# A change to a kernel

A Trainium2 kernel in raw Bass. Each change is traced through the code before it is run; then its result is given, and at the end why.

## The inputs

From the reference program:

~~~python
kernel_name = 'mk_adaln_d2_jaxref_r4_3f2461'
~~~

The reference program's inputs, by name, type and shape:

~~~text
L0_attn_query: float32 [8, 512, 256]
L0_attn_W_Q: float32 [16, 256, 1]
L0_attn_W_K: float32 [16, 256, 1]
L0_attn_W_V: float32 [16, 256, 64]
L0_attn_W_O: float32 [256, 64, 16]
L0_ffn_router_w: float32 [256, 4]
L0_ffn_router_b: float32 [4]
L0_ffn_w1: float32 [4, 256, 1024]
L0_ffn_w3: float32 [4, 256, 1024]
L0_ffn_w2: float32 [4, 1024, 256]
L0_c: float32 [8, 256]
L0_wmod: float32 [256, 1536]
L1_attn_w_qkvw: float32 [256, 1024]
L1_attn_w_out: float32 [256, 256]
L1_ffn_Wr: float32 [256, 8]
L1_ffn_br: float32 [8]
L1_ffn_W1: float32 [8, 256, 1024]
L1_ffn_W2: float32 [8, 1024, 256]
L1_c: float32 [8, 256]
L1_wmod: float32 [256, 1536]
~~~

## The kernel

This version passes the check below. Parts that the changes do not touch are left out, as marked.

~~~python
import math
import concourse.bass as bass
from concourse import mybir
fp32 = mybir.dt.float32
i32 = mybir.dt.int32
f16 = mybir.dt.float16
ALU = mybir.AluOpType
ACT = mybir.ActivationFunctionType
AX = mybir.AxisListType
B, S, D = 8, 512, 256
T = B * S
NT = T // 128
PI = math.pi
BIGW = 39680
class Sem:
    def __init__(self, sem):
        self.sem, self.n = sem, 0
    def up(self, by):
        self.n += by
        return (self, self.n)
class Queue:
    def __init__(self, name):
        self.name, self.items, self.done, self.seen = name, [], None, {}
    def wait(self, *tokens):
        most = {}
        def collect(ts):
            for t in ts:
                if isinstance(t, list):
                    collect(t)
                elif t is not None:
                    most[t[0]] = max(most.get(t[0], 0), t[1])
        collect(tokens)
        for sem, n in most.items():
            if self.seen.get(sem, 0) < n:
                self.seen[sem] = n
                self.items.append(lambda e, s=sem.sem, n=n: e.wait_ge(s, n))
    def __call__(self, f, *after, mark=True):
        self.wait(*after)
        if not mark:
            self.items.append(f)
            return None
        t = self.done.up(1)
        self.items.append(lambda e, f=f, s=t[0].sem: f(e).then_inc(s, 1))
        return t
    def dma(self, sem, out, in_, *after):
        self.wait(*after)
        t = sem.up(16)
        self.items.append(lambda e: e.dma_start(out, in_).then_inc(sem.sem, 16))
        return t
    def scatter(self, sem, out, idx, in_, *after):
        self.wait(*after)
        t = sem.up(16)
        self.items.append(lambda e: e.indirect_dma_start(
            out, bass.IndirectOffsetOnAxis(idx, 0), in_, None).then_inc(sem.sem, 16))
        return t
    def gather(self, sem, out, in_, idx, *after):
        self.wait(*after)
        t = sem.up(16)
        self.items.append(lambda e: e.indirect_dma_start(
            out, None, in_, bass.IndirectOffsetOnAxis(idx, 0)).then_inc(sem.sem, 16))
        return t
    def play(self, e):
        for f in self.items:
            f(e)
class Ring:
    def __init__(self, bufs):
        self.bufs, self.free, self.i = bufs, [[] for _ in bufs], -1
    def next(self):
        self.i = (self.i + 1) % len(self.bufs)
        free, self.free[self.i] = self.free[self.i], []
        return self.bufs[self.i], free, self.free[self.i]
def program(nc, x_in, wqk_in, wv_in, wo_in, rw_in, rb_in, w1_in, w3_in, w2_in, c0_in, m0_in,
# ... lines 73 to 75 left out
    with ctx:
        def sb(name, shape, dt=fp32):
            return ctx.enter_context(nc.sbuf_tensor(name, shape, dt))
        def sem(name):
            return Sem(ctx.enter_context(nc.semaphore(name)))
        X = sb("X", [128, NT, D])
        BIG = sb("BIG", [128, BIGW])
# ... lines 83 to 90 left out
        MOD = sb("MOD", [8, 2, 6 * D])
# ... lines 92 to 99 left out
        ps = [ctx.enter_context(nc.psum_tensor(f"ps{i}", [128, 512], fp32)) for i in range(8)]
        def dram(name, shape, dt=fp32):
            return nc.dram_tensor(name, shape, dt, kind="Internal").ap()
        def shaped(v, shape):
            if len(shape) == 1:
                return v
            names = "abcdef"[:len(shape)]
            return v.rearrange(f"p ({' '.join(names)}) -> p {' '.join(names)}",
                               **{k: s for k, s in zip(names[1:], shape[1:])})
        def view(off, *shape, dt=None, parts=128):
            n = math.prod(shape)
            words = n // 2 if dt == f16 else n
            assert off + words <= BIGW, (off, shape)
            v = BIG[0:parts, off:off + words]
            return shaped(v.bitcast(dt) if dt is not None else v, shape)
        class Area:
            def __init__(self, start):
                self.at = start
            def __call__(self, *shape, dt=None, parts=128):
                v = view(self.at, *shape, dt=dt, parts=parts)
                n = math.prod(shape)
                self.at += (n + 1) // 2 if dt == f16 else n
                return v
            def ring(self, n, *shape, dt=None):
                return Ring([self(*shape, dt=dt) for _ in range(n)])
            def pair(self, *shape):
                return self(*shape, dt=f16), self(*shape, dt=f16)
            def pairs(self, n, *shape):
                return Ring([self.pair(*shape) for _ in range(n)])
        pe, dve, act, pool, sp = (Queue(n) for n in ("pe", "dve", "act", "pool", "sp"))
        def phase_sems(n):
            for q in (pe, dve, act, pool):
                q.done = sem(f"{q.name}_{n}")
        def now(*queues):
            return [(q.done, q.done.n) for q in (queues or (pe, dve, act, pool)) if q.done.n]
        def mm(out, lhsT, rhs, start, stop, *after, mark=False):
            return pe(lambda e: e.matmul(out, lhsT, rhs, start=start, stop=stop, skip_group_check=True),
                      *after, mark=mark)
        def mm3(out, lhs, rhs, start, stop, *after, mark=False):
            mm(out, lhs[0], rhs[0], start, False, *after)
            mm(out, lhs[0], rhs[1], False, False)
            return mm(out, lhs[1], rhs[0], False, stop, mark=mark)
        def tp(out, in_, *after, mark=False, n=128):
            return pe(lambda e: e.transpose(out, in_, ident[0:n, 0:n]), *after, mark=mark)
        def tp16(out, in_, *after, mark=False):
            return pe(lambda e: e.transpose(out, in_, ident16[:, :]), *after, mark=mark)
        def copy(q, out, in_, *after):
            if q is act:
                return act(lambda e: e.activation(out, in_, ACT.Copy), *after)
            return q(lambda e: e.tensor_copy(out, in_), *after)
        def tt(q, out, a, b, op, *after):
            return q(lambda e: e.tensor_tensor(out, a, b, op), *after)
        def split(pair, src, q_lo, *after):
            h = copy(act, pair[0], src, *after)
            return [h, tt(q_lo, pair[1], src, pair[0], ALU.subtract, h)]
        def bank(i, *shape, dt=None):
            n = math.prod(shape)
            if dt == f16:
                return shaped(ps[i][:, 0:n // 2].bitcast(f16), shape)
            return shaped(ps[i][:, 0:n], shape)
        def bc(ap, axis, n):
            a = ap.unsqueeze(axis)
            shape = list(a.shape)
            shape[axis] = n
            return a.broadcast_to(shape)
        def pipeline(n, stages, begin=0, end=None):
            steps = n + len(stages) - 1
            for t in range(begin, steps if end is None else min(end, steps)):
                for s in reversed(range(len(stages))):
                    if 0 <= t - s < n:
                        stages[s](t - s)
# ... lines 171 to 175 left out
        area = Area(22912)
        WM = area(2, 2, 6 * D)
        CS = area(2, D, parts=8)
        cT = area(2, 2, 8)
        GT = area(2, 2, D, parts=8)
# ... lines 181 to 184 left out
        def load_x(i):
            xt.append(sp.dma(l_x[i], X[:, 8 * i:8 * i + 8, :], xv[:, 8 * i:8 * i + 8, :]))
# ... lines 187 to 200 left out
        def affine(ap, cmp, fill, base, pattern, cm, *after):
            return pool(lambda e: e.affine_select(out=ap, in_=ap, compare_op=cmp, fill=fill, base=base,
                                                  pattern=pattern, channel_multiplier=cm), *after)
        def iota(ap, pattern, base=0, cm=0, *after):
            return pool(lambda e: e.iota(ap, pattern, base=base, channel_multiplier=cm,
                                         allow_small_or_imprecise_dtypes=True), *after)
# ... lines 207 to 218 left out
        for l in range(2):
            for k in range(2):
                t_tp = tp(pT[:, l, k, :], CS[:, l, k * 128:(k + 1) * 128], t_silu, t_id, mark=True, n=8)
        t_cT = copy(dve, cT, pT, t_tp)
        modt, t_mods, t_row = [], [], [None] * 3
        def mod_columns(l):
            pc = bank(4, 4, 8)
            for blk in range(4):
                for k in range(2):
                    t_m = mm(pc[:, blk, :], WM[:, l, k, 128 * blk:128 * blk + 128], cT[:, l, k, :],
                             k == 0, k == 1, t_cT, t_wm[l], modt, mark=(k == 1))
            a = copy(dve, modT[:, l, :, :], pc, t_m)
            modt.append(dve(lambda e: e.tensor_scalar(modT[:, l, 2:4, :], modT[:, l, 2:4, :], 1.0, None, ALU.add), a))
        def mod_rows(l, j):
            for k in range(2):
                t_m = mm(ps[1 + j][0:8, :], cT[:, l, k, :], WM[:, l, k, 512 * j:512 * j + 512],
                         k == 0, k == 1, t_cT, t_wm[l], t_row[j], mark=(k == 1))
            t_row[j] = copy(dve, MOD[:, l, 512 * j:512 * j + 512], ps[1 + j][0:8, :], t_m)
        gview = MOD.rearrange("b l (u v d) -> b l u v d", u=2, v=3)[:, :, :, 2, :]
        cview = MOD.rearrange("b l (u v d) -> b l u v d", u=2, v=3)[:, :, :, 1, :]
        def mod_gates(l):
            g = gview[:, l]
            t1 = dve(lambda e: e.tensor_scalar(GT[:, l], g, -1.0, None, ALU.mult), t_row)
            t1 = tt(dve, GT[:, l], GT[:, l], g, ALU.max, t1)
            t1 = dve(lambda e: e.tensor_scalar(GT[:, l], GT[:, l], 0.25, None, ALU.max), t1)
            t2 = dve(lambda e: e.tensor_scalar(g, g, 0.0, 2.0, ALU.is_ge, ALU.mult), t1)
            t2 = dve(lambda e: e.scalar_tensor_tensor(out=g, in0=g, scalar=-1.0, in1=GT[:, l],
                                                      op0=ALU.add, op1=ALU.mult), t2)
            t_mods.append(dve(lambda e: e.tensor_scalar(cview[:, l], cview[:, l], 1.0, None, ALU.add), t2))
        bn_last = [None] * 4
        def tile_stats(i, *ready):
            r = i % 4
            a = dve(lambda e: e.bn_stats(bnst[:, r, :], X[:, i, :]), bn_last[r], *ready)
            bn_last[r] = dve(lambda e: e.bn_aggr(stat[:, i, :], bnst[:, r, :]), a)
            return bn_last[r]
        def rstd_of(i, j, *ready):
            a = dve(lambda e: e.tensor_scalar(rstd[:, i:j], stat[:, i:j, 1], 1e-5, None, ALU.add), *ready)
            a = act(lambda e: e.activation(rstd[:, i:j], rstd[:, i:j], ACT.Sqrt), a)
            return dve(lambda e: e.reciprocal(rstd[:, i:j], rstd[:, i:j]), a)
        def xnorm(dst, i, *after):
            return dve(lambda e: e.tensor_scalar(dst, X[:, i, :], stat[:, i, 0:1], rstd[:, i:i + 1],
                                                 ALU.subtract, ALU.mult), *after)
        def settled(i, y, t_rstd):
            a = tile_stats(i, y)
            if i % 8 == 7:
                t_rstd.append(rstd_of(i - 7, i + 1, a))
        def norm_T(l, place, rings, banks, t_stats, tiles, ends):
            xn_ring, v_ring = rings
            got = {}
            def first(n):
                xn, free, users = xn_ring.next()
                got[n] = xn, xnorm(xn, tiles[n], t_stats(tiles[n]), free), users
            def second(n):
                xn, a, users = got[n]
                bk, bfree, busers = banks.next()
                for k in range(2):
                    m = tp(bk[:, k * 128:(k + 1) * 128], xn[:, k * 128:(k + 1) * 128], a, bfree, mark=(k == 1))
                users.append(m)
                got[n] = bk, m, busers
            def third(n):
                bk, m, busers = got[n]
                b = tiles[n] // 4
                v, vfree, vusers = v_ring.next()
                a = []
                for k in range(2):
                    src, add, by = bk[:, k * 128:(k + 1) * 128], modT[:, l, k, b:b + 1], modT[:, l, 2 + k, b:b + 1]
                    if n % 2:
                        a.append(dve(lambda e, k=k, src=src, add=add, by=by: e.tensor_scalar(
                            v[:, k, :], src, by, add, ALU.mult, ALU.add), m, modt[l], vfree))
                    else:
                        a.append(act(lambda e, k=k, src=src, add=add, by=by: e.activation(
                            v[:, k, :], src, ACT.Identity, bias=add, scale=by), m, modt[l], vfree))
                busers.extend(a)
                got[n] = v, a, vusers
            def fourth(n):
                v, a, vusers = got.pop(n)
                hi, lo, src = place(n, v)
                a = copy(act, hi, src, a)
                a = tt(pool, lo, src, hi, ALU.subtract, a)
                vusers.append(a)
                ends.append(a)
            return [first, second, third, fourth]
        def gates(l, which, bk, b, *after):
            return mm(bk[:, 0:256], sel[0:8, b, :], MOD[0:8, l, (2 + 3 * which) * D:(3 + 3 * which) * D],
                      True, True, t_mods[l], t_sel, *after, mark=True)
        def slab_list(l):
            E, ins = ((4, ((w1_in, 2), (w3_in, 2), (w2_in, 8))), (8, ((v1_in, 2), (v2_in, 8))))[l]
            return [(x, n, w[x].rearrange("(k p) n -> p k n", p=128), k) for x in range(E) for n, (w, k) in enumerate(ins)]
        WD = [dram("WD0", [128, 4 * 3 * 4096], f16), dram("WD1", [128, 8 * 2 * 4096], f16)]
# ... lines 308 to 310 left out
        def converter(l, stage, halves, q_lo):
# ... lines 312 to 314 left out
            def load(c):
                x, n, src, k, hf = todo[c]
                st, free, users = stage.next()
                got[c] = st, sp.dma(st_sem[c % 2], shaped(st, (k // 2, 2048 // k)),
                                    src[:, hf * k // 2:(hf + 1) * k // 2, :], free), users
            def step(c):
                if c == 0:
                    load(0)
                if c + 1 < len(todo):
                    load(c + 1)
                x, n, src, k, hf = todo[c]
                st, a, users = got.pop(c)
                pr, pfree, pusers = halves.next()
                s_ = split(pr, st, q_lo, a, pfree)
                users.extend(s_)
                for m in range(2):
                    at = (x * 2 * nslab + m * nslab + n) * 2048 + hf * 1024
                    pusers.append(sp.dma(sv_sem[c % 2], WD[l][:, at:at + 1024], pr[m], s_))
            return [lambda c=c: step(c) for c in range(len(todo))]
        area = Area(0)
        hTh, hTl = area.pair(2, T)
        QC = area(NT, 32)
        QS = area(NT, 32)
        TH = area(NT, 32)
        DN = TH[:, 0:16, :].rearrange("p a b -> p (a b)").rearrange("p (t n) -> p t n", n=16)
        D2 = TH[:, 16:32, :].rearrange("p a b -> p (a b)").rearrange("p (t n) -> p t n", n=16)
        Wqk, Wv, Wo = area.pair(2, 32), area.pair(2, 1024), area.pair(8, D)
        stage = area.ring(2, 1024)
        halves = area.pairs(2, 1024)
        xnr, vr0 = area.ring(3, D), area.ring(2, 2, 128)
        GB = area(8, D)
        lap = area.at
        assert lap <= 22912, lap
        ts = []
        def x_stats(q4):
            for i in range(8 * q4, 8 * q4 + 8):
                a = tile_stats(i, xt[i // 8])
            ts.append(rstd_of(8 * q4, 8 * q4 + 8, a))
# ... lines 353 to 356 left out
        def weight(pair, a, b):
            t_w.extend(split([w.rearrange("p a b -> p (a b)") for w in pair], wst[:, a:b], dve, t_lw))
        tr = Ring([ps[6], ps[7]])
        t_hT = []
        stages = norm_T(0, lambda n, v: (hTh[:, :, n * 128:(n + 1) * 128], hTl[:, :, n * 128:(n + 1) * 128], v),
                        (xnr, vr0), tr, lambda i: ts[i // 8], range(NT), t_hT)
        qkp = [bank(i, 16, 32) for i in (0, 5)]
        t_qks = []
        def hT_of(i, k):
            return hTh[:, k, i * 128:(i + 1) * 128], hTl[:, k, i * 128:(i + 1) * 128]
        def qk_of(i):
            for k in range(2):
                m = mm3(qkp[i // 16][:, i % 16, :], hT_of(i, k), (Wqk[0][:, k, :], Wqk[1][:, k, :]),
                        k == 0, k == 1, t_hT[i], t_w, t_cT, mark=(k == 1))
            t_qks.append(m)
        grb = Ring([ps[1], ps[2], ps[3]])
        def gate_rows(b):
            bk, bfree, busers = grb.next()
            a = copy(dve, GB[:, b, :], bk[:, 0:256], gates(0, 0, bk, b, t_row, bfree))
            busers.append(a)
            t_gbs.append(a)
# ... lines 378 to 394 left out
        area = Area(lap)
        KVF = area.ring(2, 2, 1024)
        KVP = area.pairs(3, 2, 1024)
        cks = view(area.at, 2, 2, NT, 16, dt=f16)
        TM = area.ring(2, 2, 1024)
        HT = area.pairs(2, 8, 128)
        YG = Ring(xnr.bufs[0:2])
# ... lines 402 to 406 left out
        vr.free = [list(modt), list(t_th)]
        tr2 = tr
        t_kv0 = now(pe, dve, act, pool)
        def heads_of(ap, n=8):
            return ap.rearrange("p (h e) -> p h e", e=64)
# ... lines 412 to 510 left out
        got = l0_out(*late)
        settled(late[0], l0_proj(late[0], *got), t_x)
        t_conv = [[(s_, s_.n) for s_ in sv_sem]]
        def moe(l, E, CH, w_rt, b_rt, gated, ready, t_x, t_wd, outs, beside):
            NS = CH * NT + E - 1
            nslab = 3 if gated else 2
            span = 2 * nslab * 2048
            HB = dram(f"HB{l}", [T, 2 * D], f16)
            YT = dram(f"YT{l}", [(CH * NT + NS) * 128, D])
            area = Area(E * span // 2)
            SL = [area(NT) for c in range(CH)]
            GV = [area(NT) for c in range(CH)]
# ... lines 523 to 528 left out
            RW = area.pair(2, E)
            RB = area(E)
# ... lines 531 to 533 left out
            LG = area(NT, E)
            HR = area.ring(4, D)
            HP = area.ring(4, 2, D, dt=f16)
            HTR = area.ring(2, 4, 128, dt=f16)
# ... lines 538 to 547 left out
            def weights_in(i):
                n = E * span // 32
                t_ew.append(sp.dma(l_ew, BIG16[:, i * n:(i + 1) * n], WD[l][:, i * n:(i + 1) * n], ready, t_wd))
            def rows_T(src, *after):
                bk, bfree, busers = trb.next()
                b16 = shaped(bk[:, 0:256].bitcast(f16), (4, 128))
                for k in range(4):
                    m = tp16(b16[:, k, :], src[:, k * 128:(k + 1) * 128], *after, bfree, mark=(k == 3))
                return b16, m, busers
            got, t_lg = {}, []
            def scale_rows(b):
                sc, sfree, susers = scb.next()
                got[f"sc{b}"] = sc, susers, mm(sc[:, :], sel[0:8, b, :], MOD[0:8, l, 3 * D:5 * D], True, True,
                                               t_mods[l], t_sel, sfree, mark=True)
# ... lines 562 to 574 left out
            def h_split(i):
                h, a, husers = got[i]
                hp, pfree, pusers = HP.next()
                s_ = split((hp[:, 0, :], hp[:, 1, :]), h, pool, a, pfree)
                husers.extend(s_)
                flat = hp.rearrange("p a b -> p (a b)")
                pusers.append(sp.dma(l_hb[i % 4], HBv[:, i, :], flat, s_))
                if i >= 8:
                    weights_in(i - 8)
                got[i] = flat, s_, pusers
            def h_turn(i):
                flat, s_, pusers = got[i]
                b16, m, busers = rows_T(flat, s_)
                pusers.append(m)
                got[i] = b16, m, busers
            def h_copy(i):
                b16, m, busers = got[i]
                ht, tfree, tusers = HTR.next()
                a = copy(act, ht, b16, m, tfree)
                busers.append(a)
                got[i] = ht, a, tusers
            def logits(i):
                ht, a, tusers = got.pop(i)
                for k in range(2):
                    m = mm3(lgp[:, i, :], (ht[:, k, :], ht[:, 2 + k, :]), [w[:, k, :] for w in RW], k == 0, k == 1,
                            a, t_rw, everything, mark=(k == 1))
                tusers.append(m)
                t_lg.append(m)
# ... lines 603 to 611 left out
            AL = area(NT, E, dt=f16)
            OH = [area(NT, E) for _ in range(CH)]
# ... lines 614 to 661 left out
            PS_ = area(NT, E)
# ... lines 663 to 672 left out
            if l:
                dve.wait(now(pe, act, pool), t_hb)
            cmp_ = lap(NS, E)
            cur = tt(dve, cmp_, bc(ends_, 1, NS), bc(it128, 2, E), ALU.is_le, cur, t_it)
# ... lines 677 to 681 left out
            G = 8
# ... lines 683 to 720 left out
            HIN = area.ring(3, 2 * D, dt=f16)
            HTT = area.ring(2, 4, 128, dt=f16)
            UP = area.ring(2, 1024)
            UPT = area.pairs(1 if l else 2, 8, 128)
            YO = area.ring(2, D)
# ... lines 726 to 728 left out
            for q in (act, dve, pe, pool, sp):
                q.wait(everything, t_hb)
            wide = Ring([ps[0], ps[1], ps[2], ps[3]])
            trb = Ring([ps[6], ps[7]])
# ... lines 733 to 736 left out
            def reg(j):
                def f(e):
                    regs.pop(j - 3, None)
                    regs[j] = e.value_load(ei[0:1, j:j + 1], min_val=0, max_val=(E - 1) * span)
                pe.wait(t_ei, t_ew[-1])
                pe.items.append(f)
            def mm_w(out, lhs, j, at, n, start, stop, *after, mark=False):
                for p, (m, w) in enumerate(((0, 0), (0, 1), (1, 0))):
                    r = pe(lambda e, m=m, w=w, p=p: e.matmul(
                        out, lhs[m], BIG16[:, bass.ds(regs[j] + (w * nslab * 2048 + at), n)],
                        start=start and p == 0, stop=stop and p == 2, skip_group_check=True),
                        *after, mark=mark and p == 2)
                return r
            def fetch(j):
                h, hfree, husers = HIN.next()
                return h, pool.gather(l_hi[j % 3], h, HB, gi[:, j:j + 1], t_gi, t_hb, hfree), husers
            def turn(j, h, a, husers):
                b16, m, busers = rows_T2(h, a)
                husers.append(m)
                ht, tfree, tusers = HTT.next()
                a = copy(act, ht, b16, m, tfree)
                busers.append(a)
                return ht, a, tusers
            def rows_T2(src, *after):
                bk, bfree, busers = trb.next()
                b16 = shaped(bk[:, 0:256].bitcast(f16), (4, 128))
                for k in range(4):
                    m = tp16(b16[:, k, :], src[:, k * 128:(k + 1) * 128], *after, bfree, mark=(k == 3))
                return b16, m, busers
# ... lines 766 to 835 left out
            YI = area.ring(3, CH, 4, D)
# ... lines 837 to 844 left out
            def rows_in(g):
                gk, gfree, gusers = gb.next()
                t_g = gates(l, 1, gk, g, gfree, everything)
                y4, yfree, yusers = YI.next()
                for c in range(CH):
                    t_y4 = sp.dma(l_yi[g % 3], y4[:, c], YTv[:, c, 4 * g:4 * g + 4, :], t_ys, yfree, everything)
                got[g] = gk, t_g, gusers, y4, t_y4, yusers
            def combine(i):
                gk, t_g, gusers, y4, t_y4, yusers = got[i // 4]
                y = y4[:, 0, i % 4, :]
                a = act(lambda e: e.activation(y, y, ACT.Copy, scale=GV[0][:, i:i + 1]), t_y4)
                if CH == 2:
                    y2 = y4[:, 1, i % 4, :]
                    a = dve(lambda e: e.scalar_tensor_tensor(
                        out=y, in0=y2, scalar=GV[1][:, i:i + 1], in1=y, op0=ALU.mult, op1=ALU.add), a)
                a = tt(dve, y, y, gk[:, 0:256], ALU.mult, a, t_g)
                if i % 4 == 3:
                    gusers.append(a)
                a = tt(pool if l == 0 else dve, X[:, i, :], X[:, i, :], y, ALU.add, a)
                got[i + 100] = a
                if i % 4 == 3:
                    yusers.append(a)
                if l:
                    finished(i, a)
            def stats_in(i):
                if l == 0:
                    settled(i, got.pop(i + 100), outs)
            for g in range(3):
                rows_in(g)
            for i in range(NT + 1):
                if i < NT:
                    combine(i)
                if i % 4 == 3 and i // 4 + 3 < NT // 4:
                    rows_in(i // 4 + 3)
                if i:
                    stats_in(i - 1)
                if i >= 16 and beside:
                    next(beside)
        l_o = sem("l_o")
        ov = out.rearrange("(t p) d -> p t d", p=128)
        def finished(i, a):
            if i % 4 == 3:
                sp.dma(l_o, ov[:, i - 3:i + 1, :], X[:, i - 3:i + 1, :], a)
        def attention(t_x, before, t_x2):
            area = Area(0)
            HFh, HFl = area.pair(2, 2048)
            QK = area.ring(2, 16, 256)
            PB = area.ring(3, 2, 16, 64)
            Wq, Wu = area.pair(2, 1024), area.pair(2, 256)
            xnr, vr1 = area.ring(3, D), area.ring(2, 2, 128)
            SM = area.ring(4, 2, 16)
            RS = area.ring(1, 16, 16)
            wst = PB.bufs[0].rearrange('p q k f -> p (q k f)').rearrange('p (a b) -> p a b', a=2)
            wsu = PB.bufs[1].rearrange('p q k f -> p (q k f)')[:, 0:512].rearrange('p (a b) -> p a b', a=2)
            assert area.at <= 4 * 3 * 2048
            PV = area.ring(1, 2, 1024)
            ET = area.ring(2, 16, 16, 16)
            DF = area.ring(2, 2, 16, 16)
            OB = area.ring(2, 16, 64)
            before = now()
            l_w1 = sem("l_w1")
            sp.dma(l_w1, wst, qkvw_in.rearrange("(k p) n -> p k n", p=128), before)
            t_w1 = sp.dma(l_w1, wsu, wout_in.rearrange("(k p) n -> p k n", p=128), before)
            for q in (dve, act, pool, pe):
                q.wait(before)
            flat = "p a b -> p (a b)"
            t_wq = split([w.rearrange(flat) for w in Wq], wst.rearrange(flat), pool, t_w1)
            t_wq += split([w.rearrange(flat) for w in Wu], wsu.rearrange(flat), pool, t_w1)
            OW = dram("OW", [T * 4, 64])
            tr = Ring([ps[6], ps[7]])
            qb = Ring([ps[0], ps[1]])
            sb_ = Ring([ps[2], ps[3], ps[4]])
            eb = Ring([ps[5]])
            l_ow = [sem(f"l_ow{i}") for i in range(2)]
            def place(n, v):
                h0, b = 4 * (n // 4), n % 4
                def at(h_):
                    return h_.rearrange("p k (h b t) -> p k h b t", h=16, b=4)[:, :, h0:h0 + 4, b, :]
                return at(HFh), at(HFl), v.rearrange("p k (h t) -> p k h t", h=4)
            t_read = [None] * 16
            def norms(bh):
                ends = []
                tiles = [16 * bh + 4 * (n % 4) + n // 4 for n in range(16)]
                return ends, norm_T(1, place, (xnr, vr1), tr, lambda i: t_x[i // 8], tiles, ends)
            def project(buf, h, ci, t_h):
                qk, free, t_cp = buf
                bk, bfree, busers = qb.next()
                for k in range(2):
                    m = mm3(bk[:, 0:256], (HFh[:, k, 128 * h:128 * h + 128], HFl[:, k, 128 * h:128 * h + 128]),
                            [w[:, k, 256 * ci:256 * ci + 256] for w in Wq], k == 0, k == 1,
                            t_h, bfree, t_wq, mark=(k == 1))
                a = copy(act, qk[:, h, :], bk[:, 0:256], m, free)
                busers.append(a)
                t_cp.append(a)
                t_read[h] = m
            def scores(qk, t_cp, q2):
                pb, pfree, pusers = PB.next()
                ms = []
                for q in range(2):
                    ms.append(tt(pool, pb[:, q], bc(qk[:, 2 * q2 + q, 0:64], 1, 16), qk[:, :, 64:128], ALU.mult,
                                 t_cp, pfree, t_wq))
                bk, bfree, busers = sb_.next()
                pv = pb.rearrange("p q k (f d) -> p (q k f) d", d=4)
                for d in range(4):
                    m = mm(bk[:, :], ident[:, :], pv[:, :, d], d == 0, d == 3, ms, bfree, mark=(d == 3))
                pusers.append(m)
                return bk, m, busers
            def soft(et, efree, q2, bk, m, busers):
                s4 = bk[:, :].rearrange("p (q k f) -> p q k f", q=2, k=16)
                sm, sfree, susers = SM.next()
                df, dfree, dusers = DF.next()
                a = dve(lambda e: e.tensor_reduce(sm, s4.rearrange("p q k f -> p q f k"), AX.X, ALU.max), m, sfree)
                a = tt(dve, df, s4, bc(sm, 2, 16), ALU.subtract, a, dfree)
                busers.append(a)
                susers.append(a)
                a = act(lambda e: e.activation(et[:, :, 2 * q2:2 * q2 + 2, :].rearrange("p k q f -> p q k f"), df,
                                               ACT.Exp, scale=0.5), a, efree)
                dusers.append(a)
                return a
            def values(qk, q2, ob, ofree, et, a):
                pv, pfree, pusers = PV.next()
                ms = []
                for q in range(2):
                    ms.append(tt(dve, pv[:, q].rearrange("p (f d k) -> p f d k", f=16, d=4),
                                 bc(et[:, :, 2 * q2 + q, :].rearrange("p k f -> p f k"), 2, 4),
                                 qk[:, :, 128:192].rearrange("p k (f d) -> p f d k", d=4), ALU.mult, a, pfree))
                o2 = ob[:, 2 * q2:2 * q2 + 2, :]
                r = dve(lambda e: e.tensor_reduce(o2, pv.rearrange("p q (n k) -> p (q n) k", k=16), AX.X, ALU.add), ms, ofree)
                pusers.append(r)
                return r, ms[-1]
            def totals(et, a):
                bk, bfree, busers = eb.next()
                for k in range(16):
                    m = mm(bk[:, 0:256], ident[:, :], et[:, k].rearrange("p q f -> p (q f)"), k == 0, k == 15,
                           a, bfree, mark=(k == 15))
                return bk, m, busers
            def finish(c, qk, qusers, ob, ousers, r, bk, m, busers):
                bh, ci = c // 4, c % 4
                rs, rfree, rusers = RS.next()
                a = dve(lambda e: e.reciprocal(rs.rearrange("p q f -> p (q f)"), bk[:, 0:256]), m, rfree)
                busers.append(a)
                a = tt(dve, rs4(ob), rs4(ob), bc(rs, 3, 4), ALU.mult, a, r)
                rusers.append(a)
                a = tt(dve, ob, ob, qk[:, :, 192:256], ALU.mult, a)
                qusers.append(a)
                for b in range(4):
                    r0 = (ci * 8 + bh * 4 + b) * 512
                    ousers.append(sp.dma(l_ow[c % 2], OW[r0:r0 + 512, :].rearrange("(h t) f -> t h f", t=32),
                                         ob[32 * b:32 * b + 32, :, :], a))
            def rs4(ob):
                return ob.rearrange("p q (f d) -> p q f d", d=4)
            ends, stages = norms(0)
            bufs = [(*QK.next(), )]
            bufs[0] = (bufs[0][0], bufs[0][1], [], bufs[0][2])
            stages += [lambda n: None,
                       lambda n: [project(bufs[0][:3], h, 0, ends[0:n + 1]) for h in range(n - 3, n + 1)]
                       if n % 4 == 3 else None]
            for t in range(21):
                yield
                pipeline(16, stages, t, t + 1)
            everything = now()
            for r in (sb_, eb):
                r.free = [list(everything) for _ in r.bufs]
            for q in (dve, act):
                q.wait(everything)
            chunk, sc, sf = {}, {}, {}
            N = 64
            def do_scores(s_):
                if s_ < N:
                    qk, free, t_cp, qusers = bufs[s_ // 8]
                    sc[s_] = scores(qk, t_cp, s_ % 8)
            def do_soft(s_):
                if s_ < N:
                    if s_ % 8 == 0:
                        chunk[s_ // 8] = ET.next()
                    et, efree, eusers = chunk[s_ // 8]
                    sf[s_] = soft(et, efree, s_ % 8, *sc.pop(s_))
            do_scores(0)
            do_scores(1)
            do_soft(0)
            pend = None
            for s_ in range(N):
                c, q2 = s_ // 8, s_ % 8
                qk, free, t_cp, qusers = bufs[c]
                et, efree, eusers = chunk[c]
                if q2 == 0:
                    ob, ofree, ousers = OB.next()
                if c == 3 and q2 == 0:
                    ends, stages = norms(1)
                    stages[3] = (lambda f: lambda n: (act.wait(t_read[4 * (n // 4):4 * (n // 4) + 4]), f(n)))(stages[3])
                def tick(n):
                    if c == 3:
                        pipeline(16, stages, 4 * q2 + n, 4 * q2 + n + 1)
                if c < 7:
                    if q2 == 1:
                        nq, nfree, nusers = QK.next()
                        bufs.append((nq, nfree, [], nusers))
                    if c == 3:
                        heads = range(4 * (q2 - 2), 4 * (q2 - 2) + 4) if 2 <= q2 < 6 else ()
                    else:
                        heads = range(3 * (q2 - 1), 3 * (q2 - 1) + 3 + (q2 == 5)) if 1 <= q2 < 6 else ()
                tick(0)
                if c < 7:
                    for h in heads:
                        project(bufs[c + 1][:3], h, (c + 1) % 4, ends[0:4 * (h // 4) + 4])
                tick(1)
                do_scores(s_ + 2)
                tick(2)
                do_soft(s_ + 1)
                tick(3)
                r, last = values(qk, q2, ob, ofree, et, sf[s_])
                if q2 == 7:
                    tot = totals(et, [sf[8 * c + n] for n in range(8)])
                    eusers.extend([last, tot[1]])
                    pend = (c, qk, qusers, ob, ousers, r, *tot)
                if q2 == 0 and pend:
                    finish(*pend)
                    pend = None
            finish(*pend)
            t_ow = [(s_, s_.n) for s_ in l_ow]
            everything = now()
            area = Area(0)
            OI, OIP, OIT, YG = area.ring(4, D), area.ring(2, 2, D, dt=f16), area.ring(2, 4, 128, dt=f16), area.ring(2, D)
            for q in (dve, act, pool, pe, sp):
                q.wait(everything)
            OWv = OW.rearrange("(t p r) f -> t p (r f)", p=128, r=4)
            l_oi = [sem(f"l_oi{i}") for i in range(4)]
            gb = Ring([ps[2], ps[3]])
            GS = area.ring(2, D)
            got = {}
            def w_load(i):
                oi, free, users = OI.next()
                got[i] = oi, sp.dma(l_oi[i % 4], oi, OWv[i], t_ow, free), users
            def w_split(i):
                oi, a, users = got[i]
                op_, pfree, pusers = OIP.next()
                s_ = split((op_[:, 0, :], op_[:, 1, :]), oi, pool, a, pfree)
                users.extend(s_)
                got[i] = op_.rearrange("p a b -> p (a b)"), s_, pusers
            def w_turn(i):
                fl, s_, pusers = got[i]
                bk, bfree, busers = tr.next()
                b16 = shaped(bk[:, 0:256].bitcast(f16), (4, 128))
                for k in range(4):
                    m = tp16(b16[:, k, :], fl[:, k * 128:(k + 1) * 128], s_, bfree, mark=(k == 3))
                pusers.append(m)
                got[i] = b16, m, busers
            def w_copy(i):
                b16, m, busers = got[i]
                ot, tfree, tusers = OIT.next()
                a = copy(act, ot, b16, m, tfree)
                busers.append(a)
                got[i] = ot, a, tusers
            def w_product(i):
                if i % 4 == 0:
                    gk, gfree, gusers = gb.next()
                    gs, sfree, susers = GS.next()
                    a = copy(act, gs, gk[:, 0:256], gates(1, 0, gk, i // 4, gfree), sfree)
                    gusers.append(a)
                    got["g"] = gs, susers, a
                ot, a, tusers = got[i]
                bk, bfree, busers = qb.next()
                for k in range(2):
                    m = mm3(bk[:, 0:256], (ot[:, k, :], ot[:, 2 + k, :]), [w[:, k, :] for w in Wu], k == 0, k == 1,
                            a, bfree, mark=(k == 1))
                tusers.append(m)
                got[i] = bk, m, busers, got["g"]
            def w_add(i):
                bk, m, busers, (gs, susers, t_g) = got.pop(i)
                yg, yfree, yusers = YG.next()
                y = tt(dve, yg, bk[:, 0:256], gs, ALU.mult, m, yfree, t_g)
                busers.append(y)
                if i % 4 == 3:
                    susers.append(y)
                y = tt(dve, X[:, i, :], X[:, i, :], yg, ALU.add, y)
                yusers.append(y)
                settled(i, y, t_x2)
            pipeline(NT, [w_load, lambda i: None, w_split, w_turn, w_copy, w_product, w_add])
        t_x1 = []
        if phases >= 2:
            before = now()
            phase_sems(1)
            beside = attention(t_x1, None, t_x2 := []) if phases >= 3 else None
            moe(0, 4, 2, rw_in, rb_in, True, before, t_x, t_conv, t_x1, beside)
            t_conv = [[(s_, s_.n) for s_ in sv_sem]]
            t_x = t_x1
        if phases >= 3:
            for _ in beside:
                pass
            t_x = t_x2
        if phases >= 4:
            before = now()
            phase_sems(3)
            moe(1, 8, 1, wr_in, br_in, False, before, t_x, t_conv, t_out := [], None)
            t_x = t_out
        if phases < 4:
            for i in range(3, NT, 4):
                finished(i, now())
        sp.wait((l_o, l_o.n))
        block = ctx.enter_context(nc.Block())
        block.sync(sp.play)
        block.gpsimd(pool.play)
        block.scalar(act.play)
        block.vector(dve.play)
        block.tensor(pe.play)
def lay_out(i, np):
    a = {k: np.ascontiguousarray(v) for k, v in i.items()}
# ... lines 1152 to 1163 left out
def kernel(**inputs):
# ... lines 1165 to 1169 left out
    args = [nc.dram_tensor(k, v.shape, mybir.dt.from_np(v.dtype), kind="ExternalInput").ap() for k, v in arrays.items()]
    out = nc.dram_tensor("out_0", (T, D), fp32, kind="ExternalOutput").ap()
# ... lines 1172 to 1175 left out
~~~

## The check

Each version is built for the chip and then run in the instruction-level simulator with its race detector on. The run must end, and the outputs must be finite and agree with the reference within bounds. A version can fail by a data race, a semaphore race, a deadlock, NaN or inf, wrong values, a read of memory that it has not written, or a refusal by the build. The simulator fills memory that was never written with NaN and refuses most reads of bytes that still belong to an earlier tile.

## Change 1, to the kernel above

~~~diff
--- before.py
+++ after.py
@@ -282,7 +282,7 @@
                 a = []
                 for k in range(2):
                     src, add, by = bk[:, k * 128:(k + 1) * 128], modT[:, l, k, b:b + 1], modT[:, l, 2 + k, b:b + 1]
-                    if n % 2:
+                    if l == 0 and n % 2:
                         a.append(dve(lambda e, k=k, src=src, add=add, by=by: e.tensor_scalar(
                             v[:, k, :], src, by, add, ALU.mult, ALU.add), m, modt[l], vfree))
                     else:
@@ -291,13 +291,15 @@
                 busers.extend(a)
                 got[n] = v, a, vusers
             def fourth(n):
-                v, a, vusers = got.pop(n)
+                v, a, vusers = got[n]
                 hi, lo, src = place(n, v)
-                a = copy(act, hi, src, a)
+                got[n] = hi, lo, src, copy(act, hi, src, a), vusers
+            def fifth(n):
+                hi, lo, src, a, vusers = got.pop(n)
                 a = tt(pool, lo, src, hi, ALU.subtract, a)
                 vusers.append(a)
                 ends.append(a)
-            return [first, second, third, fourth]
+            return [first, second, third, fourth, fifth]
         def gates(l, which, bk, b, *after):
             return mm(bk[:, 0:256], sel[0:8, b, :], MOD[0:8, l, (2 + 3 * which) * D:(3 + 3 * which) * D],
                       True, True, t_mods[l], t_sel, *after, mark=True)
@@ -891,7 +893,7 @@
             QK = area.ring(2, 16, 256)
             PB = area.ring(3, 2, 16, 64)
             Wq, Wu = area.pair(2, 1024), area.pair(2, 256)
-            xnr, vr1 = area.ring(3, D), area.ring(2, 2, 128)
+            xnr, vr1 = area.ring(3, D), area.ring(3, 2, 128)
             SM = area.ring(4, 2, 16)
             RS = area.ring(1, 16, 16)
             wst = PB.bufs[0].rearrange('p q k f -> p (q k f)').rearrange('p (a b) -> p a b', a=2)
@@ -901,6 +903,8 @@
             ET = area.ring(2, 16, 16, 16)
             DF = area.ring(2, 2, 16, 16)
             OB = area.ring(2, 16, 64)
+            OI, OIP, OIT = area.ring(4, D), area.ring(2, 2, D, dt=f16), area.ring(2, 4, 128, dt=f16)
+            YG, GS = area.ring(2, D), area.ring(2, D)
             before = now()
             l_w1 = sem("l_w1")
             sp.dma(l_w1, wst, qkvw_in.rearrange("(k p) n -> p k n", p=128), before)
@@ -915,7 +919,7 @@
             qb = Ring([ps[0], ps[1]])
             sb_ = Ring([ps[2], ps[3], ps[4]])
             eb = Ring([ps[5]])
-            l_ow = [sem(f"l_ow{i}") for i in range(2)]
+            l_ow = [sem(f"l_ow{i}") for i in range(8)]
             def place(n, v):
                 h0, b = 4 * (n // 4), n % 4
                 def at(h_):
@@ -937,11 +941,11 @@
                 busers.append(a)
                 t_cp.append(a)
                 t_read[h] = m
-            def scores(qk, t_cp, q2):
+            def scores(qk, t_cp, q2, by=(pool, pool)):
                 pb, pfree, pusers = PB.next()
                 ms = []
                 for q in range(2):
-                    ms.append(tt(pool, pb[:, q], bc(qk[:, 2 * q2 + q, 0:64], 1, 16), qk[:, :, 64:128], ALU.mult,
+                    ms.append(tt(by[q], pb[:, q], bc(qk[:, 2 * q2 + q, 0:64], 1, 16), qk[:, :, 64:128], ALU.mult,
                                  t_cp, pfree, t_wq))
                 bk, bfree, busers = sb_.next()
                 pv = pb.rearrange("p q k (f d) -> p (q k f) d", d=4)
@@ -961,17 +965,17 @@
                                                ACT.Exp, scale=0.5), a, efree)
                 dusers.append(a)
                 return a
-            def values(qk, q2, ob, ofree, et, a):
+            def values(qk, q2, ob, ofree, et, a, by=(dve, dve)):
                 pv, pfree, pusers = PV.next()
                 ms = []
                 for q in range(2):
-                    ms.append(tt(dve, pv[:, q].rearrange("p (f d k) -> p f d k", f=16, d=4),
+                    ms.append(tt(by[q], pv[:, q].rearrange("p (f d k) -> p f d k", f=16, d=4),
                                  bc(et[:, :, 2 * q2 + q, :].rearrange("p k f -> p f k"), 2, 4),
                                  qk[:, :, 128:192].rearrange("p k (f d) -> p f d k", d=4), ALU.mult, a, pfree))
                 o2 = ob[:, 2 * q2:2 * q2 + 2, :]
                 r = dve(lambda e: e.tensor_reduce(o2, pv.rearrange("p q (n k) -> p (q n) k", k=16), AX.X, ALU.add), ms, ofree)
                 pusers.append(r)
-                return r, ms[-1]
+                return r, ms
             def totals(et, a):
                 bk, bfree, busers = eb.next()
                 for k in range(16):
@@ -989,92 +993,19 @@
                 qusers.append(a)
                 for b in range(4):
                     r0 = (ci * 8 + bh * 4 + b) * 512
-                    ousers.append(sp.dma(l_ow[c % 2], OW[r0:r0 + 512, :].rearrange("(h t) f -> t h f", t=32),
-                                         ob[32 * b:32 * b + 32, :, :], a))
+                    t_o = sp.dma(l_ow[c], OW[r0:r0 + 512, :].rearrange("(h t) f -> t h f", t=32),
+                                 ob[32 * b:32 * b + 32, :, :], a)
+                ousers.append(t_o)
+                for b in range(4):
+                    stored[8 * ci + 4 * bh + b] = t_o
             def rs4(ob):
                 return ob.rearrange("p q (f d) -> p q f d", d=4)
-            ends, stages = norms(0)
-            bufs = [(*QK.next(), )]
-            bufs[0] = (bufs[0][0], bufs[0][1], [], bufs[0][2])
-            stages += [lambda n: None,
-                       lambda n: [project(bufs[0][:3], h, 0, ends[0:n + 1]) for h in range(n - 3, n + 1)]
-                       if n % 4 == 3 else None]
-            for t in range(21):
-                yield
-                pipeline(16, stages, t, t + 1)
-            everything = now()
-            for r in (sb_, eb):
-                r.free = [list(everything) for _ in r.bufs]
-            for q in (dve, act):
-                q.wait(everything)
-            chunk, sc, sf = {}, {}, {}
-            N = 64
-            def do_scores(s_):
-                if s_ < N:
-                    qk, free, t_cp, qusers = bufs[s_ // 8]
-                    sc[s_] = scores(qk, t_cp, s_ % 8)
-            def do_soft(s_):
-                if s_ < N:
-                    if s_ % 8 == 0:
-                        chunk[s_ // 8] = ET.next()
-                    et, efree, eusers = chunk[s_ // 8]
-                    sf[s_] = soft(et, efree, s_ % 8, *sc.pop(s_))
-            do_scores(0)
-            do_scores(1)
-            do_soft(0)
-            pend = None
-            for s_ in range(N):
-                c, q2 = s_ // 8, s_ % 8
-                qk, free, t_cp, qusers = bufs[c]
-                et, efree, eusers = chunk[c]
-                if q2 == 0:
-                    ob, ofree, ousers = OB.next()
-                if c == 3 and q2 == 0:
-                    ends, stages = norms(1)
-                    stages[3] = (lambda f: lambda n: (act.wait(t_read[4 * (n // 4):4 * (n // 4) + 4]), f(n)))(stages[3])
-                def tick(n):
-                    if c == 3:
-                        pipeline(16, stages, 4 * q2 + n, 4 * q2 + n + 1)
-                if c < 7:
-                    if q2 == 1:
-                        nq, nfree, nusers = QK.next()
-                        bufs.append((nq, nfree, [], nusers))
-                    if c == 3:
-                        heads = range(4 * (q2 - 2), 4 * (q2 - 2) + 4) if 2 <= q2 < 6 else ()
-                    else:
-                        heads = range(3 * (q2 - 1), 3 * (q2 - 1) + 3 + (q2 == 5)) if 1 <= q2 < 6 else ()
-                tick(0)
-                if c < 7:
-                    for h in heads:
-                        project(bufs[c + 1][:3], h, (c + 1) % 4, ends[0:4 * (h // 4) + 4])
-                tick(1)
-                do_scores(s_ + 2)
-                tick(2)
-                do_soft(s_ + 1)
-                tick(3)
-                r, last = values(qk, q2, ob, ofree, et, sf[s_])
-                if q2 == 7:
-                    tot = totals(et, [sf[8 * c + n] for n in range(8)])
-                    eusers.extend([last, tot[1]])
-                    pend = (c, qk, qusers, ob, ousers, r, *tot)
-                if q2 == 0 and pend:
-                    finish(*pend)
-                    pend = None
-            finish(*pend)
-            t_ow = [(s_, s_.n) for s_ in l_ow]
-            everything = now()
-            area = Area(0)
-            OI, OIP, OIT, YG = area.ring(4, D), area.ring(2, 2, D, dt=f16), area.ring(2, 4, 128, dt=f16), area.ring(2, D)
-            for q in (dve, act, pool, pe, sp):
-                q.wait(everything)
             OWv = OW.rearrange("(t p r) f -> t p (r f)", p=128, r=4)
             l_oi = [sem(f"l_oi{i}") for i in range(4)]
-            gb = Ring([ps[2], ps[3]])
-            GS = area.ring(2, D)
             got = {}
             def w_load(i):
                 oi, free, users = OI.next()
-                got[i] = oi, sp.dma(l_oi[i % 4], oi, OWv[i], t_ow, free), users
+                got[i] = oi, sp.dma(l_oi[i % 4], oi, OWv[i], stored[i], free), users
             def w_split(i):
                 oi, a, users = got[i]
                 op_, pfree, pusers = OIP.next()
@@ -1097,7 +1028,7 @@
                 got[i] = ot, a, tusers
             def w_product(i):
                 if i % 4 == 0:
-                    gk, gfree, gusers = gb.next()
+                    gk, gfree, gusers = qb.next()
                     gs, sfree, susers = GS.next()
                     a = copy(act, gs, gk[:, 0:256], gates(1, 0, gk, i // 4, gfree), sfree)
                     gusers.append(a)
@@ -1116,10 +1047,91 @@
                 busers.append(y)
                 if i % 4 == 3:
                     susers.append(y)
-                y = tt(dve, X[:, i, :], X[:, i, :], yg, ALU.add, y)
+                y = tt(pool, X[:, i, :], X[:, i, :], yg, ALU.add, y)
                 yusers.append(y)
-                settled(i, y, t_x2)
-            pipeline(NT, [w_load, lambda i: None, w_split, w_turn, w_copy, w_product, w_add])
+                got[i] = y
+            def w_settle(i):
+                settled(i, got.pop(i), t_x2)
+            w_stages = [w_load, lambda i: None, w_split, w_turn, w_copy, w_product, w_add, w_settle]
+            w_beside = ((), (0,), (1,), (), (2,), (3, 4), (5,), (6,), (7,))
+            stored = {}
+            def w_tiles(c):
+                return [8 * (m % 4) + 4 * (m // 4) + b for m in w_beside[c] for b in range(4)]
+            def w_step(c, t):
+                tiles = w_tiles(c)
+                pipeline(len(tiles), [lambda n, f=f: f(tiles[n]) for f in w_stages], t, t + 1)
+            ends, stages = norms(0)
+            bufs = [(*QK.next(), )]
+            bufs[0] = (bufs[0][0], bufs[0][1], [], bufs[0][2])
+            stages += [lambda n: None,
+                       lambda n: [project(bufs[0][:3], h, 0, ends[0:n + 1]) for h in range(n - 3, n + 1)]
+                       if n % 4 == 3 else None]
+            for t in range(21):
+                yield
+                pipeline(16, stages, t, t + 1)
+            everything = now()
+            for r in (sb_, eb):
+                r.free = [list(everything) for _ in r.bufs]
+            for q in (dve, act):
+                q.wait(everything)
+            chunk, sc, sf = {}, {}, {}
+            N = 64
+            def do_scores(s_):
+                if s_ < N:
+                    qk, free, t_cp, qusers = bufs[s_ // 8]
+                    sc[s_] = scores(qk, t_cp, s_ % 8, ((dve, dve), (dve, pool), (pool, pool))[min(s_, 2)])
+            def do_soft(s_):
+                if s_ < N:
+                    if s_ % 8 == 0:
+                        chunk[s_ // 8] = ET.next()
+                    et, efree, eusers = chunk[s_ // 8]
+                    sf[s_] = soft(et, efree, s_ % 8, *sc.pop(s_))
+            do_scores(0)
+            do_scores(1)
+            do_soft(0)
+            pend = None
+            for s_ in range(N):
+                c, q2 = s_ // 8, s_ % 8
+                qk, free, t_cp, qusers = bufs[c]
+                et, efree, eusers = chunk[c]
+                if q2 == 0:
+                    ob, ofree, ousers = OB.next()
+                if c == 3 and q2 == 0:
+                    ends, stages = norms(1)
+                    stages[3] = (lambda f: lambda n: (act.wait(t_read[4 * (n // 4):4 * (n // 4) + 4]), f(n)))(stages[3])
+                def tick(n):
+                    w0 = 0 if c == 5 else 2
+                    if n % 2 and q2 >= w0:
+                        w_step(c, 2 * (q2 - w0) + n // 2)
+                    if c == 3:
+                        pipeline(16, stages, 4 * q2 + n, 4 * q2 + n + 1)
+                if c < 7:
+                    if q2 == 1:
+                        nq, nfree, nusers = QK.next()
+                        bufs.append((nq, nfree, [], nusers))
+                    if c == 3:
+                        heads = range(4 * (q2 - 2), 4 * (q2 - 2) + 4) if 2 <= q2 < 6 else ()
+                    else:
+                        heads = range(3 * (q2 - 1), 3 * (q2 - 1) + 3 + (q2 == 5)) if 1 <= q2 < 6 else ()
+                tick(0)
+                if c < 7:
+                    for h in heads:
+                        project(bufs[c + 1][:3], h, (c + 1) % 4, ends[0:4 * (h // 4) + 4])
+                tick(1)
+                do_scores(s_ + 2)
+                tick(2)
+                do_soft(s_ + 1)
+                tick(3)
+                r, last = values(qk, q2, ob, ofree, et, sf[s_], (dve, pool if s_ >= 61 else dve))
+                if q2 == 7:
+                    tot = totals(et, [sf[8 * c + n] for n in range(8)])
+                    eusers.extend([*last, tot[1]])
+                    pend = (c, qk, qusers, ob, ousers, r, *tot)
+                if q2 == 0 and pend:
+                    finish(*pend)
+                    pend = None
+            finish(*pend)
+            pipeline(4, [lambda n, f=f: f(w_tiles(8)[n]) for f in w_stages])
         t_x1 = []
         if phases >= 2:
             before = now()
~~~

### Trace

1. Hunks in order.
 - `third`: layer 1 always uses act for the PSUM-to-`v` step.
 - `fourth` is split into `fourth` (act copy to hi) and `fifth` (pool subtract to lo, then `vusers`, `ends`), so `norm_T` returns five stages.
 - `vr1` goes from 2 to 3 slots.
 - `OI, OIP, OIT, YG, GS` are allocated after `OB` instead of at `Area(0)`.
 - `l_ow` goes from 2 to 8 semaphores.
 - `scores` and `values` take an engine pair, and `values` returns both tokens.
 - `finish` records `stored[tile]`. The post-attention `everything` wait and ps[2]/ps[3] `gb` are gone, and `gates` now takes `qb` (ps[0], ps[1]).
 - `w_add` adds on pool and `w_settle` is new. `w_beside`, `w_tiles` and `w_step` interleave the output projection with chunks 1, 2 and 4 to 7.
 - The block from `norms(0)` to `finish(*pend)` is moved, with `range(21)` kept.

2. Can the v ring lose its guard after the split? In layer 0, with 2 slots, `third(n+2)` runs at t=n+4. `pipeline` iterates stages in reverse, so `fifth(n)` at t=n+4 has already done `vusers.append(a)`. The pool token implies the act copy finished, because pool waited on it. In layer 1, with 3 slots, reuse happens at t=n+5. The guard holds. The layer 0 caller's pipeline lines are left out, so nothing is claimed about them.

3. Space, in words:
 - HF 4096, QK to 12288, PB to 18432, Wq to 20480, Wu to 20992.
 - xnr to 21760, vr1 (3*256) to 22528, SM to 22656, RS to 22912, which is under the asserted 24576.
 - PV to 24960, ET to 33152, DF to 34176, OB to 36224.
 - OI to 37248, OIP to 37760, OIT to 38272, YG to 38784, GS to 39296.
 
 BIGW is 39680, so `view`'s assert passes with 384 words (1536 bytes) left.

4. Does the longer stage list still fit its drivers? For `norms(0)` the list is [first, second, third, fourth, fifth], then `stages += [lambda n: None, lambda n: [project(...)] if n % 4 == 3 else None]`. That makes seven stages with the projection at index 6. `pipeline(16, stages, t, t + 1)` has steps = 16 + 7 - 1 = 22, t = 0..21. The driver is `for t in range(21)`, t = 0..20.
 - t=9: stage 6 gets n=3, heads 0..3.
 - t=13: n=7, heads 4..7.
 - t=17: n=11, heads 8..11.
 - t=20: stage 6 gets n=14, which is not 3 mod 4, so nothing is projected.
 - t=21 would give n=15, heads 12..15, and it is never called.
 
 With four stages the projection sat at index 5 and n=15 fell on t=20.

5. Does anything else project heads 12..15 of chunk 0? The main loop calls `project(bufs[c + 1][:3], ...)`, chunks 1 to 7 only. After the generator's 21 yields, control goes on to `everything = now()`, and `for _ in beside` only drains those yields. `bufs[0]` therefore keeps heads 12..15 unwritten by any projection.

6. What is read there? `scores` reads `qk[:, :, 64:128]` over all 16 heads, and q for heads 12..15 at q2=6,7. `values` reads `qk[:, :, 128:192]`, and `finish` reads `qk[:, :, 192:256]`. QK slot 0 is at words 4096..8192 and heads 12..15 are at 7168..8192, which are f16 elements 14336..16384. `weights_in` of moe(0) fills BIG16 up to E*span = 49152 elements, so the bytes were written. By `at = (x * 2 * nslab + m * nslab + n) * 2048`, expert 1 starts at 12288, and 14336..16384 is its slab n=1, m=0: the high half of w3. The bytes are not unwritten memory, and BIG is one tensor, so no tile ownership changes.

7. Would they be NaN? A pair of f16 values read as fp32 takes its exponent from the second f16. An ordinary weight below 1 in size has a pattern below 0x3C00 plus sign, which gives an fp32 magnitude under 2^-7, typically far smaller. The values are finite and near zero. For the 16 heads in chunk 0, four keys act as roughly zero scores with zero values yet carry softmax weight, and queries 12..15 and their multiplying factor in 192:256 are near zero. `stored` for ci=0, bh=0 covers tiles 0..3, so 512 tokens get a wrong attention result. It then passes through Wu, the gate, the residual, and the routing of moe(1). Nothing later corrects it.

8. Is that stale read a race first? The weight DMAs are awaited by pe through `pe.wait(t_ei, t_ew[-1])`. The later `everything` puts dve behind pe's work, and in `scores` pool waits on `t_cp`, act's copies, which wait on pe, so order exists.

9. Second norms, c == 3: ticks give t=0..31 against 20 steps. At q2=2, `tick(0)` runs t=8, so `fifth` has ended n=0..4 and `ends[0:4]` exists. At q2=5, t=20, all 16 exist. The `act.wait(t_read...)` before `fourth` also covers `fifth`, since pool waits on the act copy. `fourth(12)` at t=15 precedes the new reads of heads 12.. at t=20.

10. Interleaved output projection. m = c holds: `8*(m%4)+4*(m//4)+b` equals `8*ci+4*bh+b`, the OW block read by `OWv[i]`.
 - Chunk 1 loads at q2=2, after `finish` of chunk 0 at q2=0.
 - Chunk 5 has 8 tiles, 15 steps, and t=0..15 is driven. Its m=4 tiles load from t=4 (q2=2), after finish of chunk 4.
 - Four-tile chunks need 11 steps and get 12.
 - `stored` is the fourth DMA's token, 64 on its own semaphore. The Trainium skill's DMA page says only the full count proves landing, and 64 is the full count here.

11. X: m=2 writes tiles 16..19 in chunk 4, after the chunk 3 `xnorm` reads on dve. Pool waits on a later dve token. `settled` waits on the pool add. Tiles 7, 15, 23, 31 settle in that order, so `t_x2` is indexed correctly. `qb` and `tr` hand over with their free lists. Pool operands in `scores`, `values` and `w_add` are all in SBUF; the PSUM multiply in `w_add` stays on dve, as the PSUM page requires.

12. Weighing: the added accesses are ordered and fit. The missing 22nd step is certain on every schedule and leaves four heads of chunk 0 holding leftover weight bits, finite and ordered. The forecast is a completed run whose output disagrees with the reference.

Verdict before the run: it gives wrong values (chance of passing: 4 in 100).

### Result

The version failed with a data race.

~~~text
PsumBankConflict: PSUM bank conflict (core 0): DVE READ(ps1) and the earlier PE WRITE(ps1) both use PSUM bank 1, partitions 0-31, and nothing orders them: the earlier instruction is PE instruction #7053 and engine DVE is only synchronized with PE instructions through #7037.
Prior Instruction I-31257 :  PE Matmult out=[dt.float32@ps1_set:[[512, 128], [1, 256]]] in=[dt.float16@BIG_set+38400:[[79360, 128], [1, 256]], dt.float16@BIG_set+7808:[[79360, 128], [1, 128]]] start_tensor_calc=False stop_tensor_calc=True tile_size=(128, 128) tile_position=(0, 0)  update:S[pe_2]++1
Current Instruction I-8572 : DVE TensorTensor wait:S[act_2]>=145 out=[dt.float32@BIG_set+38272:[[39680, 128], [1, 256]]] in=[dt.float32@ps1_set:[[512, 128], [1, 256]], dt.float32@BIG_set+38784:[[39680, 128], [1, 256]]] op=AluOpType.mult  update:S[dve_2]++1
~~~

## Trying a fix

DVE's multiply in `w_add` reads ps1 into YG (BIG+38272), while PE #7053 has overwritten ps1. Half-precision offsets 7808 and 38400 identify HFl k=1, head 13 and Wq column 512: chunk 2's projection. Tile 0's `w_product` runs at c=1, q2=4, `tick(3)`; `w_add` only at q2=5, `tick(1)`. Between them `project` takes heads 12 to 15. The gate takes ps0, the product ps1, head 12 ps0, head 13 ps1, whose free list still lacks the multiply. The change's `w_step` interleaving over shared `qb` set this off; step 10 missed it. A repair must register the reader before another `qb.next()`. `tr` is unsafe: the gate's extra turn would hit an uncopied transpose. Product and multiply in one stage suffice. Step 4's missing 22nd step needs `range(22)` too.

~~~diff
--- before.py
+++ after.py
@@ -1053,5 +1053,6 @@
             def w_settle(i):
                 settled(i, got.pop(i), t_x2)
-            w_stages = [w_load, lambda i: None, w_split, w_turn, w_copy, w_product, w_add, w_settle]
+            w_stages = [w_load, lambda i: None, w_split, w_turn, w_copy,
+                        lambda i: (w_product(i), w_add(i)), w_settle]
             w_beside = ((), (0,), (1,), (), (2,), (3, 4), (5,), (6,), (7,))
             stored = {}
@@ -1067,5 +1068,5 @@
                        lambda n: [project(bufs[0][:3], h, 0, ends[0:n + 1]) for h in range(n - 3, n + 1)]
                        if n % 4 == 3 else None]
-            for t in range(21):
+            for t in range(22):
                 yield
                 pipeline(16, stages, t, t + 1)
~~~

Every taker of `qb` now records its reader before the next one takes a bank. Seven stages need 10 steps for four tiles and 14 for eight, within the 12 and 16 driven. `range(22)` projects heads 12 to 15 after `fifth(15)` at t=19. All waits still point at earlier queued work, so no deadlock arises, and no space is added. The remaining risk is a fault later in the run that the first message hid, or in left-out lines. Chance of passing: 87 in 100.

The patched version passed the check.

The run confirms that both edits together pass; the patched version was not run on a chip. The patch cures the reuse by queueing the multiply before another take. It gives up the one-step gap between product and multiply. No run tested `range(22)` alone.

"A repair must register the reader before another `qb.next()`" is stricter than the rule: registration before that bank's own next turn suffices. A bank outside `qb` would do under the same condition.

## Why change 1 failed

`Ring.next` hands over the release tokens already in the list, and `pe(...)` turns them into waits at once; a token appended after those waits are queued lands in the list already handed over, where neither they nor any later take of the bank sees it. Before the change, `w_product` also used `qb`, but the output pipeline ran alone after `everything`, `w_add(i)` ran before `w_product(i + 1)`, and the gates had ps[2] and ps[3].

A second rule: a pipeline needs n + stages - 1 steps, here 22.

A chip would be harmed. PE can overwrite the product before it is read, and the Trainium skill's PSUM page says a TensorE write and a VectorE access to one bank and quadrant at once collide.

The trace in hindsight. Step 11 failed in its sentence "`qb` and `tr` hand over with their free lists", which is false for `qb`. The try names step 10, which left the bank handover out but did not assert it. The sentence in step 11 assumed that each reader is registered before the bank comes round again. Steps 9 and 10 had the tick schedule in hand, but never laid `project`'s `qb.next()` calls between `w_product` and `w_add`.

The claim of step 12 that "the added accesses are ordered" was therefore false.

The missing 22nd step in step 4 is real by count, and the patched version supplies it with `range(22)`. Its effect on values (steps 6 and 7) was not seen in a run, since the race stopped the version first and the patch mended both together.

To carry over. When a pipelined stage is interleaved with other users of the same PSUM ring, list the `next()` calls between a bank's take and the line that records its reader. As many further takes as the ring has banks reuse it with an empty free list.
